# A change to a kernel

A Trainium2 kernel in Tile. Each change is traced through the code before it is run; then its result is given, and at the end why.

## The reference

~~~python
import numpy as np
import jax
import jax.numpy as jnp
def _softmax(x, axis=-1):
    return jax.nn.softmax(x, axis=axis)
def _gelu(x):
    return jax.nn.gelu(x, approximate=True)
def _silu(x):
    return jax.nn.silu(x)
def _sigmoid(x):
    return jax.nn.sigmoid(x)
def _layernorm(x, axis=-1, eps=1e-5):
    m = jnp.mean(x, axis=axis, keepdims=True)
    v = jnp.var(x, axis=axis, keepdims=True)
    return (x - m) / jnp.sqrt(v + eps)
def _scatter_add(tgt, idx, src, axis=0):
    return tgt.at[idx].add(src)
def _segment_sum(src, seg, n):
    return jax.ops.segment_sum(src, seg, n)
kernel_name = 'mk_adj_resnorm_d2_adj_512_050c91'
def setup_inputs(seed: int = 0):
    np.random.seed(seed)
    _w = jnp.asarray
    def _rec_inputs():
        import jax
        import jax.numpy as jnp
        _gk = jax.random.key(seed)
        x = -0.0002928 + 1 * jax.random.normal(jax.random.fold_in(_gk, 1), (3327, 512), jnp.float32)
        _a = jax.random.bernoulli(jax.random.fold_in(_gk, 2), 0.00961827, (3327, 3327))
        _af = _a.astype(jnp.float32)
        adj = _af
        return x, adj
    x, adj = _rec_inputs()
    def _L0_gnn_setup():
        import jax, jax.numpy as jnp
        import numpy as np
        N = 8192
        D = 512
        L = 2
        NEG_SLOPE = 0.01
        def _gat_layer(x, W, adj):
            proj = x @ W
            Wh, Ws = jnp.split(proj, 2, axis=-1)
            scores = Wh @ Ws.T
            a = jax.nn.softmax(scores, axis=-1) * adj
            out = a @ Wh
            out = out + x
            return jax.nn.leaky_relu(out, NEG_SLOPE)
        key = jax.random.key(seed)
        k1, k2, k3 = jax.random.split(key, 3)
        inputs = jax.random.normal(k1, (N, D), dtype=jnp.float32)
        adj = jax.random.randint(k2, (N, N), 0, 2).astype(jnp.float32)
        W_stack = jax.random.normal(k3, (L, D, 2 * D), dtype=jnp.float32) * (1.0 / np.sqrt(D))
        return {'inputs': inputs, 'adj': adj, 'W_stack': W_stack}
    _L0_gnn_all = _L0_gnn_setup()
    _L0_gnn_in = {k: v for k, v in _L0_gnn_all.items() if k in ('W_stack', )}
    del _L0_gnn_all
    def _L1_gnn_setup():
        import jax, jax.numpy as jnp
        import numpy as np
        def _bin_sign(v):
            return jnp.sign(v)
        def _bin_sign_z(v):
            return jnp.maximum(jnp.sign(v), 0.0)
        key = jax.random.key(seed)
        k1, k2, k3 = jax.random.split(key, 3)
        N, D_IN, D_OUT = (8192, 512, 512)
        x = jax.random.normal(k1, (N, D_IN), dtype=jnp.float32)
        support = jax.random.uniform(k2, (N, N), dtype=jnp.float32)
        weight = jax.random.normal(k3, (D_OUT, D_IN), dtype=jnp.float32)
        return {'x': x, 'support': support, 'weight': weight}
    _L1_gnn_all = _L1_gnn_setup()
    _L1_gnn_in = {k: v for k, v in _L1_gnn_all.items() if k in ('weight', )}
    del _L1_gnn_all
    return {
        "x": x,
        "adj": adj,
        "L0_gnn_W_stack": _L0_gnn_in["W_stack"],
        "L1_gnn_weight": _L1_gnn_in["weight"],
    }
def reference(x, adj, L0_gnn_W_stack, L1_gnn_weight):
    import jax
    import jax.numpy as jnp
    def _L0_gnn_ref(inputs, adj, W_stack):
        import jax, jax.numpy as jnp
        import numpy as np
        N = 8192
        D = 512
        L = 2
        NEG_SLOPE = 0.01
        def _gat_layer(x, W, adj):
            proj = x @ W
            Wh, Ws = jnp.split(proj, 2, axis=-1)
            scores = Wh @ Ws.T
            a = jax.nn.softmax(scores, axis=-1) * adj
            out = a @ Wh
            out = out + x
            return jax.nn.leaky_relu(out, NEG_SLOPE)
        x = inputs
        for l in range(W_stack.shape[0]):
            x = _gat_layer(x, W_stack[l], adj)
        return x
    def _L1_gnn_ref(x, support, weight):
        import jax, jax.numpy as jnp
        import numpy as np
        def _bin_sign(v):
            return jnp.sign(v)
        def _bin_sign_z(v):
            return jnp.maximum(jnp.sign(v), 0.0)
        bw = _bin_sign(weight)
        ba = _bin_sign_z(x)
        xw = ba @ bw.T
        out = support @ xw
        return jax.nn.relu(out)
    x = _layernorm(x + _L0_gnn_ref(x, adj, L0_gnn_W_stack), axis=-1)
    x = _layernorm(x + _L1_gnn_ref(x, adj, L1_gnn_weight), axis=-1)
    return x
_drawn_inputs = setup_inputs
def setup_inputs(seed=0):
    import zlib
    import numpy as np
    out = dict(_drawn_inputs(seed))
    spreads = {}
    factors = {}
    for name, (base, spread) in spreads.items():
        noise = np.random.default_rng([zlib.crc32(name.encode()), seed]).standard_normal(out[name].shape)
        drawn = base * np.exp(spread * noise) if base else spread * noise
        out[name] = jnp.asarray(drawn.astype(out[name].dtype))
    for name, factor in factors.items():
        out[name] = (out[name] * factor).astype(out[name].dtype)
    return out
~~~

## The kernel

This version passes the check below. Parts that the changes do not touch are left out, as marked.

~~~python
from contextlib import ExitStack
import concourse.bass as bass
import concourse.tile as tile
from concourse import mybir
from concourse.bass import ts
from concourse.masks import make_identity
from concourse._compat import with_exitstack
F32 = mybir.dt.float32
F16 = mybir.dt.float16
F8 = mybir.dt.float8e4
BF16 = mybir.dt.bfloat16
I32 = mybir.dt.int32
# ... lines 13 to 16 left out
P = 128
# ... lines 18 to 20 left out
HW = CW // 2
# ... lines 22 to 27 left out
QUADS = ((1, 2, 3, 4, 5), (1, 2, 3, 4, 5))
# ... lines 29 to 47 left out
):
    nc = tc.nc
    N, D = x.shape
    L = w_stack.shape[0]
# ... lines 52 to 55 left out
    NQ = NT // 2
# ... lines 57 to 69 left out
    keep = ctx.enter_context(tc.tile_pool(name="keep", bufs=1))
    ring = ctx.enter_context(tc.tile_pool(name="ring", bufs=2))
    ops = ctx.enter_context(tc.tile_pool(name="ops", bufs=2))
    small = ctx.enter_context(tc.tile_pool(name="small", bufs=4))
    ps_ch = ctx.enter_context(tc.tile_pool(name="ps_ch", bufs=3, space=PSUM))
    ps_acc = ctx.enter_context(tc.tile_pool(name="ps_acc", bufs=4, space=PSUM))
    ps_tr = ctx.enter_context(tc.tile_pool(name="ps_tr", bufs=1, space=PSUM))
    LOOK = 2 * NQ + 5
    SBUFS = LOOK + 4
    def slot(shape, dtype, name):
        return ring.tile(shape, dtype, tag="s", bufs=SBUFS, name=name)
# ... lines 81 to 101 left out
    deg = keep.tile([P, NQ, HW], F8, name="deg")
    nc.vector.memset(deg.rearrange("p g i -> p (g i)").bitcast(F32), 0.0)
    dull = keep.tile([P, 2 * HW], F8, name="dull")
# ... lines 105 to 112 left out
    adj_d = tc.dram_tile([NQ, P, NQ, 2, HW], F8, name="adj_d")
# ... lines 114 to 120 left out
    def load_rows(eng, dst, src, r):
        cut = r - r % 16
        engines = eng if isinstance(eng, tuple) else (eng,)
# ... lines 124 to 127 left out
    def load_laid(eng, dst, src, n):
        full = n // B
        cut = (n - full * B) // 16 * 16
        for a in range(P // B):
            if full:
                eng.dma_start(
# ... lines 134 to 136 left out
            for lo, hi in ((0, cut), (cut, n - full * B)):
                if lo < hi:
                    eng.dma_start(
# ... lines 140 to 150 left out
    def seven(lane, name, multiply, c11, c12, c21, c22):
        pool, tag = lane
        bank, held = {}, {}
# ... lines 154 to 157 left out
        def copied(i, b):
            if not held:
                two = slot([P, 2, HW], F32, f"h_{name}")
                held.update(zip(("p5", "u2"), (two[:, 0], two[:, 1])))
            nc.scalar.copy(held[i], bank[b])
# ... lines 163 to 167 left out
        return [
# ... lines 169 to 171 left out
            lambda: (product(3, "Y", False), add(c12, bank["Y"], held["u2"])),
            lambda: (product(7, "Z", False), add(c22, bank["Z"], held["p5"])),
# ... lines 174 to 178 left out
    def sums_by(eng, *of):
        return [
            lambda to=to, a=a, b=b, op=op: eng.tensor_tensor(to, a, b, op) for to, a, b, op in of
        ]
    def left_sums(a11, a12, a21, a22, s1, s2, s3, s4, eng=nc.vector):
        return sums_by(
            eng, (s1, a21, a22, ALU.add), (s2, s1, a11, ALU.subtract),
            (s3, a11, a21, ALU.subtract), (s4, a12, s2, ALU.subtract),
# ... lines 187 to 194 left out
        for w, _ in todo:
# ... lines 196 to 205 left out
        at = [
            ((i + 0.5) / len(part), n, do) if callable(do) else (do[0], n, do[1])
            for n, part in enumerate(lists) for i, do in enumerate(part)
        ]
        for _, _, do in sorted(at, key=lambda e: e[:2]):
# ... lines 211 to 229 left out
    def quad_sums(l, i, pair0, pair1):
# ... lines 231 to 234 left out
        held = [slot([P, 4, P], F32, f"xh{e}_{l}_{i}") for e in range(2)]
        at = {n: held[n // 4][:, n % 4] for n in range(6)}
# ... lines 237 to 240 left out
        def sub(to, a, b, eng=nc.gpsimd):
            eng.tensor_tensor(to, a, b, ALU.subtract)
        def add(to, a, b, eng=nc.gpsimd):
            eng.tensor_tensor(to, a, b, ALU.add)
# ... lines 245 to 317 left out
    def sums_w(l):
        wsum_of[l] = ops.tile([P, 4, 2, HD], F32, tag="gb", bufs=1, name=f"wsum_{l}")
# ... lines 320 to 340 left out
    def project(l, pre):
# ... lines 342 to 356 left out
        def transpose_first(lane, pair):
            pool, tag = lane
            if pair == 0:
                xTs[0] = pre.tile([P, KD, CW], F32, tag="xT", bufs=2, name=f"xT_{l}_0")
# ... lines 361 to 369 left out
        def transpose_x_begin(c):
            xTs[c] = pre.tile([P, KD, CW], F32, tag="xT", bufs=2, name=f"xT_{l}_{c}")
# ... lines 372 to 379 left out
        wa = pre.tile([P, KD, D], F32, tag="wa", bufs=1, name=f"wa_{l}")
# ... lines 381 to 395 left out
        m = pre.tile([P, KD, D], F32, tag="m", bufs=1, name=f"m_{l}")
        if l == 0:
            m_of[l] = [m[:, 0:2], m[:, 2:4]]
        msum = pre.tile([P, 4, 2, HD], F32, tag="msum", bufs=1, name=f"msum_{l}")
# ... lines 400 to 404 left out
        def keys(c, a, of):
# ... lines 406 to 409 left out
            def store():
                to = xs_d[l][q]
                eng = nc.sync if q // 2 in QUADS[l] else nc.gpsimd
                for raw in (A11, A12, A22):
                    eng.dma_start(out=to[:, raw], in_=of[raw])
                eng.dma_start(out=to[:, S1 : S2 + 1], in_=of["s12"])
                eng.dma_start(out=to[:, S4 : S3 + 1], in_=of["s34"])
# ... lines 417 to 494 left out
        def sums_m():
            of = left(*m_of[l])
            run(left_sums(
                *(of[i] for i in (A11, A12, A21, A22, S1, S2, S3, S4)),
                eng=nc.gpsimd if l else nc.vector,
# ... lines 500 to 565 left out
    def attention(l, att):
# ... lines 567 to 574 left out
        ga = ops.tile([P, 7, 2, HW], F32, tag="ga", bufs=1, name=f"ga_{l}")
        gb = ops.tile([P, 5, 2, HW], F32, tag="gb", bufs=1, name=f"gb_{l}")
# ... lines 577 to 588 left out
        def query_sums(c):
            def sub(r, a, b, eng=nc.vector):
                eng.tensor_tensor(extra(c, r), a, b, ALU.subtract)
# ... lines 592 to 629 left out
        def quad_scores(c, i):
            mine = halves_of(c)
            w = len(mine) * P
            for q in (2 * i, 2 * i + 1):
                for g in mine:
                    sc[g, q] = slot([P, 2, HW], F32, f"s_{l}_{g}_{q}")
            lo, hi = mine[0], mine[-1]
# ... lines 637 to 642 left out
            def fresh(n):
                at[n] = att.tile([P, w], F32, tag=n, bufs=1, name=f"q{n}_{l}_{c}_{i}")
# ... lines 645 to 673 left out
            for r, b, name in (
                (11, "P", "c10"), (8, "Q", "c21"), (23, "P", "c11"), (14, "Q", "c31"),
                (22, "Q", "u2"), (1, "P", "c30"), (25, "Q", "u3"), (20, "R", "c01"),
                (4, "P", "c20"), (13, "R", "c00"),
            ):
                got.append((place[r] + 0.03, lambda b=b, name=name: keep_as(b, name)))
            for r, b, name, other in (
                (16, "R", "c10", "c10"), (12, "P", "c31", "c31"), (9, "R", "c11", "c11"),
                (21, "Q", "c10", "c10"), (7, "P", "c00", "c00"), (24, "S", "u3", "u3"),
                (6, "P", "c01", "c01"), (5, "Q", "c01", "c01"), (15, "S", "c20", "c20"),
                (18, "P", "c21", "c21"), (2, "Q", "c11", "c11"), (10, "T", "c21", "c21"),
                (17, "V", "c30", "c30"), (0, "T", "c31", "c31"),
            ):
                got.append((
                    place[r] + 0.082, lambda name=name, b=b, other=other: out(name, b, other)
                ))
            got += [
                (place[21] + 0.09, lambda: seed("Q", "u2")),
                (place[6] + 0.09, lambda: more("c30")),
                (4.2, lambda: more("c00")),
            ]
            tops = [(g, q) for q in (2 * i, 2 * i + 1) for g in mine]
            for n, (g, q) in enumerate(tops):
                place_ = ((4.79, 5.49, 5.79, 6.49) if i < NQ // 2 - 1 else (4.35, 4.79, 5.35, 5.79))[n]
                got.append((place_, lambda g=g, q=q: maximum(g, q)))
            for at_, do in got:
                k = int(at_ // 1)
                early.setdefault(v + k, []).append((at_ - k, do))
        def maximum(i, q):
            t = sc[i, q]
            if q == NQ - 1 and pad:
                nc.vector.tensor_scalar(
                    t[:, 1], t[:, 1], there[:, 0:1], there[:, 1:2], ALU.mult, ALU.add
                )
            if q == 1:
                top[i] = att.tile([P, 2, HW], F32, tag=f"top{i % 2}", bufs=1,
                                  name=f"top_{l}_{i}")
                nc.vector.tensor_tensor(top[i], sc[i, 0], t, ALU.max)
            elif q > 1:
                nc.vector.tensor_tensor(top[i], top[i], t, ALU.max)
        def scores(c, q, s):
            if dense(c) and q // 2 in quads:
                if (q % 2, s) == (0, 0):
                    quad_scores(c, q // 2)
                return []
            mine = halves_of(c)
            if s == 0:
                for i in mine:
                    sc[i, q] = slot([P, 2, HW], F32, f"s_{l}_{i}_{q}")
            w = len(mine) * P
            lo, hi = sc[mine[0], q][:, :, :w], sc[mine[-1], q][:, :, HW - w :]
            c11, c21, c12, c22 = lo[:, 0], lo[:, 1], hi[:, 0], hi[:, 1]
            def copied(name, bank):
                ch[name] = att.tile([P, w], F32, tag=name, bufs=1, name=f"{name}_{l}_{c}_{q}")
                nc.scalar.copy(ch[name], ch[bank])
            def z1():
                product(c, q, "Z", A11, B11, True)
                ch["X"] = ps_ch.tile([P, w], F32, tag="ch", name=f"pX_{l}_{c}_{q}")
                nc.scalar.copy(ch["X"], ch["Z"])
            def y5():
                product(c, q, "Y", S1, T1, True)
                copied("p5", "Y")
            def z6():
                product(c, q, "Z", S2, T2, False)
                copied("u2", "Z")
            def y3():
                product(c, q, "Y", S4, B22, False)
            def add12():
                nc.vector.tensor_tensor(c12, ch["Y"], ch["u2"], ALU.add)
            def z7():
                product(c, q, "Z", S3, T3, False)
            def add22():
                nc.vector.tensor_tensor(c22, ch["Z"], ch["p5"], ALU.add)
            def x2():
                product(c, q, "X", A12, B21, False)
                nc.scalar.copy(c11, ch["X"])
            def z4():
                product(c, q, "Z", A22, T4, False)
                nc.scalar.copy(c21, ch["Z"])
            if s == 1:
# ... lines 754 to 760 stand in the diff
                    for i, plan in zip(mine, plans):
                        for (n, at), do in zip(plan, column_max(i)):
                            early.setdefault(v + n, []).append((at, do))
            if s == 0:
                return [(0.06, z1), (0.31, y5), (0.56, z6), (0.81, y3), (0.94, add12)]
            return [
                (0.02, z7), (0.15, add22), (0.35, x2), (0.68, z4),
            ] + [(0.62, lambda i=i: maximum(i, q)) for i in mine[1:]]
        def column_max(g):
            w = HW // B
            part = small.tile([P, w], F32, tag="mxq", bufs=1, name=f"mxq_{l}_{g}")
            quad = small.tile([P, P // B, w], F32, tag="mx4", bufs=1, name=f"mx4_{l}_{g}")
            whole = small.tile([P, w], F32, tag="mx", bufs=1, name=f"mx_{l}_{g}")
            t = top[g]
            folded, turned = t[:, 0], t[:, 1]
            copy = nc.vector.tensor_copy if g < 1 else nc.scalar.copy
            def offsets():
                off[g] = att.tile([P, HW], F32, tag="off", bufs=1, name=f"off_{l}_{g}")
                return off[g]
            def fold():
                nonlocal folded
                if g % 2:
                    folded = att.tile([P, HW], F32, tag="fold", bufs=1, name=f"fold_{l}_{g}")
                nc.vector.tensor_tensor(folded, t[:, 0], t[:, 1], ALU.max)
            def turn():
                nonlocal turned
                if g % 2:
                    turned = offsets()
                nc.vector.transpose(turned, folded)
                nc.vector.reduce_max(
                    part, turned.rearrange("p (r u) -> p r u", u=B), axis=AX.X
                )
            def across():
                for a in range(P // B):
                    copy(quad[:B, a], part[ts(a, B)])
                nc.vector.reduce_max(
                    whole[:B], quad[:B].rearrange("p a r -> p r a"), axis=AX.X
                )
            def along():
                for a in range(1, P // B):
                    copy(whole[ts(a, B)], whole[:B])
            def back():
                to = off[g] if g % 2 else offsets()
                nc.vector.transpose(
                    to.rearrange("p (r u) -> p r u", u=B),
                    whole.unsqueeze(2).to_broadcast([P, w, B]),
                )
                if half_cols(g)[1] < HW:
                    nc.vector.memset(to[:, half_cols(g)[1] :], -FAR)
            return fold, turn, across, along, back
        def load_adj(g, q):
            i0, n = half_cols(g)
            at = att.tile([P, 2, HW], F32, tag="adj", bufs=4, name=f"adj_{l}_{g}_{q}")
            adj[g, q] = at
            def some(j, m, w=HW):
                k = j * N + i0
                if k + m * N <= N * N:
                    return adjT.rearrange("j i -> (j i)")[k : k + m * N].rearrange(
                        "(j i) -> j i", i=N
                    )[:, :w]
                return adjT[j : j + m, i0 : i0 + w]
            j1, j2 = 2 * q * P, (2 * q + 1) * P
            r = rows(2 * q + 1)
            if r == P:
                nc.sync.dma_start(
                    out=at, in_=some(j1, 2 * P).rearrange("(a p) i -> p a i", p=P)
                )
                return
            nc.sync.dma_start(out=at[:, 0], in_=some(j1, P))
            cut = r - r % 16
            nc.sync.dma_start(out=at[:cut, 1], in_=some(j2, cut))
            nc.sync.dma_start(out=at[cut : r - 1, 1], in_=some(j2 + cut, r - 1 - cut))
            nc.sync.dma_start(out=at[r - 1 : r, 1, :n], in_=some(j2 + r - 1, 1, n))
            if n < HW:
                nc.sync.dma_start(out=at[r - 1 : r, 1, n:], in_=some(j2 + r - 2, 1)[:, n:])
            nc.sync.dma_start(out=at[r:, 1], in_=some(j2, P - r))
        def spread(g):
            nc.scalar.copy(beside[l][:, 0], off[g])
        def shift(g, q):
            s = sc[g, q]
            at = beside[l][:, 0:1]
            nc.vector.tensor_tensor(s, s, at.to_broadcast([P, 2, HW]), ALU.subtract)
        def exponential(g, q):
            if q == 0:
                total[g] = att.tile([P, 2, HW], F32, tag="total", name=f"total_{l}_{g}")
                nc.scalar.activation(total[g], sc[g, q], AF.Exp)
            nc.scalar.activation(sc[g, q], sc[g, q], AF.Exp)
        def running(g, q):
            if q > 0:
                nc.vector.tensor_tensor(total[g], total[g], sc[g, q], ALU.add)
        def masked(g, q):
            s = sc[g, q]
            nc.vector.tensor_tensor(s, s, adj[g, q], ALU.mult)
# ... lines 854 to 860 stand in the diff
            for a in range(2):
                nc.gpsimd.tensor_tensor(deg[:, g], deg[:, g], adj[g, q][:, a], ALU.add, saturate=False)
        def keep_blocks(g, q):
            nc.gpsimd.dma_start(out=adj_d[g][:, q], in_=adj.pop((g, q, "b")))
        def exact(g, q):
            at = adj.pop((g, q))
            i = g * NQ + q
            at = at.rearrange("p a i -> p (a i)")
            nc.vector.scalar_tensor_tensor(
                dull, at, 0.0, at, ALU.is_gt, ALU.not_equal, accum_out=cnt[:, i : i + 1],
                saturate=False,
            )
        def sums(g, q, s):
            t = att.tile([P, 3, P], F32, tag="as", bufs=3, name=f"as_{l}_{g}_{q}")
            a11, a21, a12, a22 = s[:, 0, :P], s[:, 0, P:], s[:, 1, :P], s[:, 1, P:]
            s2, s3, s4 = (t[:, i] for i in range(3))
            nc.gpsimd.tensor_tensor(s3, a11, a21, ALU.subtract)
            nc.gpsimd.tensor_tensor(a21, a21, a22, ALU.add)
            nc.gpsimd.tensor_tensor(s2, a21, a11, ALU.subtract)
            nc.gpsimd.tensor_tensor(s4, a12, s2, ALU.subtract)
            asum[g, q] = a11, a12, s2, s3, a21, s4, a22
        def load_ws(g, q):
            t = att.tile([P, 4, HD], F32, tag="ws", bufs=WS, name=f"ws_{l}_{g}_{q}")
            nc.sync.dma_start(out=t, in_=ws_d[l][q])
            ws[g, q] = t
        def values(g, q):
            sc.pop((g, q))
            a = asum.pop((g, q))
            t = ws.pop((g, q))
            w = wh[q]
            b = w[:, 0], w[:, 1], t[:, 1], t[:, 2], t[:, 0], w[:, 2], t[:, 3]
            if q == 0:
                acc[g] = [
                    ps_acc.tile([P, 2, HD], F32, tag="acc", name=f"acc_{l}_{g}_{i}")
                    for i in range(4)
                ]
            def one(i):
                nc.tensor.matmul(
                    acc[g][i // 2][:, i % 2], a[i], b[i],
                    start=(q == 0 and i % 2 == 0), stop=(q == NQ - 1), skip_group_check=True,
                )
            got = [((i + 0.5) / 7, lambda i=i: one(i)) for i in range(7)]
            if q == NQ - 1:
                got += [
                    (at, lambda i=i: take_out(g, i))
                    for i, at in ((1, 0.34), (3, 0.59), (5, 0.91), (6, 1.06))
                ]
            return got
        def take_out(g, i):
            def s(name):
                out_[name] = att.tile([P, HD], F32, tag=f"o{name}", bufs=1,
                                      name=f"o{name}_{l}_{g}")
                return out_[name]
            if i == 1:
                out_[g] = [
                    ring.tile([P, D], F32, tag="h", name=f"h_{l}_{t}") for t in half_tiles(g)
                ]
            lo, hi = (out_.get(g) or (None, None))
            if i == 1:
                nc.scalar.copy(s("p1"), acc[g][0][:, 0])
                nc.vector.tensor_tensor(lo[:, :HD], acc[g][0][:, 1], out_["p1"], ALU.add)
            elif i == 3:
                nc.vector.tensor_tensor(s("u2"), acc[g][1][:, 0], out_["p1"], ALU.add)
                nc.vector.tensor_tensor(s("u3"), acc[g][1][:, 1], out_["u2"], ALU.add)
            elif i == 5:
                c12 = lo[:, HD:]
                nc.vector.tensor_tensor(c12, acc[g][2][:, 0], out_["u2"], ALU.add)
                nc.vector.tensor_tensor(hi[:, HD:], acc[g][2][:, 0], out_["u3"], ALU.add)
                nc.vector.tensor_tensor(c12, acc[g][2][:, 1], c12, ALU.add)
            elif i == 6:
                nc.vector.tensor_tensor(hi[:, :HD], acc[g][3][:, 0], out_["u3"], ALU.add)
        def finish(g):
            sm = total[g][:, 0]
            nc.gpsimd.tensor_tensor(sm, sm, total[g][:, 1], ALU.add)
            pz = beside[l][:, 1].rearrange("p (i r) -> p i r", i=2)
            rz = small.tile([P, 2], F32, tag="rz", name=f"rz_{l}_{g}")
            hs = out_.pop(g)
            mine = half_tiles(g)
            held = {}
            def norm():
                for i in range(2):
                    nc.tensor.transpose(pz[:, i], sm[:, ts(i, P)], ident)
                nc.vector.reduce_sum(rz, pz, axis=AX.X)
                nc.vector.reciprocal(rz, rz)
            def fetch(i):
                t = mine[i]
                span = slice(t * P, t * P + rows(t))
                for name, src in (("xres", x1_d), ("x0", x)) if last else (("xres", x),):
                    xr = ring.tile([P, D], F32, tag="xr", name=f"{name}_{l}_{t}")
                    load_rows(nc.sync, xr, src[span, :], rows(t))
                    held[i, name] = xr
            def scaled(i):
                r = rows(mine[i])
                nc.vector.scalar_tensor_tensor(
                    hs[i][:r], hs[i][:r], rz[:r, i : i + 1], held[i, "xres"][:r],
                    ALU.mult, ALU.add,
                )
            def leaky(i):
                hh = hs[i]
                r = rows(mine[i])
                nc.vector.scalar_tensor_tensor(
                    hh[:r], hh[:r], NEG_SLOPE, hh[:r], ALU.mult, ALU.max
                )
            def stored(i):
                t, hh = mine[i], hs[i]
# ... lines 966 to 972 stand in the diff
                    scaled(i)
                leaky(i)
                stored(i)
            def statistics(i):
                t, hh = mine[i], hs[i]
                r = rows(t)
                st = small.tile([P, 6], F32, tag="bn", name=f"bn_{t}")
                nc.vector.bn_stats(st[:r], hh[:r])
                nc.vector.bn_aggr(mv[:r, t, :], st[:r])
            def signs(i):
                t, hh = mine[i], hs[i]
                r = rows(t)
                top_ = att.tile([P, HD], F16, tag="op1", bufs=1, name=f"ba_{t}")
                nc.vector.tensor_scalar(
                    top_[:r], hh[:r, HD:], mv[:r, t, 0:1], FIELD, ALU.is_gt, ALU.mult
                )
                if g < SOON:
                    to = att.tile([P, HD], F16, tag="ou2", bufs=1, name=f"pk_{t}")
                else:
                    to = packed(t)
                nc.vector.scalar_tensor_tensor(
                    to[:r], hh[:r, :HD], mv[:r, t, 0:1], top_[:r], ALU.is_gt, ALU.add
                )
                if g < SOON:
                    nc.gpsimd.dma_start(out=pk_d[:, t], in_=to)
            def sign(i):
                statistics(i)
                signs(i)
            fetch(0)
            wait = [lambda: None] if g == NQ - 2 else []
            if not last:
                fetch(1)
                return wait + [
                    norm, lambda: scaled(0), lambda: residual(0), lambda: scaled(1),
                    lambda: residual(1),
                ]
            if g < NQ - 3:
                return [
                    norm, lambda: scaled(0), lambda: leaky(0),
                    lambda: (stored(0), fetch(1)), lambda: statistics(0), lambda: signs(0),
                    lambda: scaled(1), lambda: leaky(1), lambda: stored(1),
                    lambda: statistics(1), lambda: signs(1),
                ]
            return wait + [
                norm, lambda: residual(0), lambda: sign(0), lambda: fetch(1), lambda: None,
                lambda: residual(1), lambda: sign(1),
            ] if g < NQ - 1 else [
                norm, lambda: residual(0), lambda: (sign(0), fetch(1)),
                lambda: residual(1), lambda: sign(1),
            ]
        if last:
            wts = {}
            def load_weight(k):
                wts[k] = ring.tile([P, D], F32, tag="h", name=f"wT_{k}")
                nc.sync.dma_start(out=wts[k], in_=weightT[ts(k, P), :])
            for k in range(KD):
                early[4 * k - 24] = [(0.9, lambda k=k: load_weight(k))]
                early[4 * k - 22] = [(0.7, lambda k=k: binary_weight(k, wts.pop(k)))]
            for n, do in enumerate(checks):
                early.setdefault(NQ * SOON + 2 + n, []).append((0.66, do))
            n0, n1 = len(ahead) - LOOK + 1, len(steps)
            some = part(0, 0, SOON) + part(0, SOON, EARLY)
            for n, e in enumerate(some):
                at = n * (n1 - n0) / len(some)
                early.setdefault(n0 + int(at), []).append(
                    (0.15 + 0.75 * (at - int(at)), lambda e=e: aggregate(*e))
                )
            early.setdefault(n1 - 2, []).append((0.9, lambda: constants(0, NT - 2)))
            for n in range(3):
                early.setdefault(n1 - 4 + n, []).append((0.95, lambda n=n: load_h(n)))
        else:
            end = len(ahead) - LOOK
            parts = []
            for i in range(2 * KD):
                h, t = divmod(i, KD)
                early[end - 22 + 2 * i] = [(0.9, lambda h=h, t=t: load_w_laid(l + 1, h, t))]
                early.setdefault(end - 6 + i, []).append(
                    (0.75, lambda h=h, t=t: turn_w(l + 1, h, t))
                )
            def begin_m():
                m_of[l + 1] = [
                    ops.tile([P, 2, D], F32, tag="xs", name=f"m{e}_{l + 1}") for e in range(2)
                ]
            early[end + 3] = [(0.9, lambda: load_w(l + 1, 0))]
            n = len(steps) - end - 3
            early[end + 2] = [(0.2, begin_m)]
            for i, do in enumerate(product_m(l + 1, ch_lane)):
                early.setdefault(end + 3 + i * n // (KD * KD), []).append(
                    (0.3 + 0.4 * (i % 2), do)
                )
            early.setdefault(end + 7, []).append((0.6, lambda: parts.extend(sums_w(l + 1))))
            def turn_first(a):
                if a == 0:
                    x_first[l + 1] = ops.tile(
                        [P, KD, CW], F32, tag="ga", bufs=1, name=f"xT_{l + 1}_0"
                    )
                turn_x(x_first[l + 1], a, laid.pop(0))
            def load_first(a):
                laid.append(slot([P, P // B, P], F32, f"xr_{l + 1}_{a}"))
                load_laid(nc.sync, laid[-1], x1_d[ts(a, P), :], P)
            def keys_of_first(a):
                of, todo = key_sums(l + 1, a, a, x_first[l + 1])
                run(todo)
                keys_first[l + 1, a] = of, []
            laid, n = [], len(steps)
            for a in range(CT):
                early.setdefault(n - 9 + a, []).append((0.9, lambda a=a: load_first(a)))
                early.setdefault(n - 4 + a // 2, []).append((0.45, lambda a=a: turn_first(a)))
            for a in range(CT // 2):
                early.setdefault(n - 2, []).append((0.6 + a / 10, lambda a=a: keys_of_first(a)))
            for i in range(4):
                early.setdefault(end + 7 + i, []).append((0.65, lambda: parts.pop(0)()))
        first = NQ * (NQ - 3) - 4
        mine = [i for i, e in enumerate(steps) if e[1] % L == l]
        late = [i for i in mine if i >= first][::-1]
        alone = list(range(11 - LOOK, -2, 2))
        room = [i for i, e in enumerate(steps[:first]) if e[1] % L != l and 3 <= e[1] < 10]
        places = alone + [
            room[n * len(room) // (len(late) - len(alone))] for n in range(len(late) - len(alone))
        ]
        blocks = {i: steps[i] for i in mine if i < first}
        blocks.update({i: steps[j] for i, j in zip(places, late)})
        later, after = [], []
        for v in range(-LOOK - 4, len(steps)):
            u = v + LOOK
            if 0 <= v + WS - 1 < len(steps):
                load_ws(*steps[v + WS - 1])
            if 0 <= v + 4 < len(steps):
                load_adj(*steps[v + 4])
            if v + 4 in blocks and (v + 4 < 0 or blocks[v + 4] != steps[v + 4]):
                load_adj(*blocks[v + 4])
            if 0 <= u + 2 < len(ahead):
                c, q, h = ahead[u + 2]
                if h == 0:
                    load_xs(c, q)
            if u == -4:
                load_gs(0, 0, 7)
            c, i = divmod(u, 2 * NQ)
            if 0 <= c < NC - 1 and 22 <= i < 25:
                load_gs(c + 1, 2 * i - 44, 1 if i == 24 else 2)
            if dense(c) and i == 0 and quads:
                for n, at, do in query_sums(c):
                    early.setdefault(v + n, []).append((at, do))
            work, after = after, []
            if 0 <= c < NC - 1 and i == 2 * NQ - 1:
                work += [
                    (at, lambda c=c, n=n: load_gs(c + 1, n)) for n, at in ((5, 0.43), (6, 0.8))
                ]
            if 0 <= v + 3 < len(steps):
# ... lines 1122 to 1134 stand in the diff
                    (0.6, lambda: narrow(*of)), (0.61, lambda: degrees(*of)),
                    (0.66, lambda: exact(*of)),
                ]
                after.append((0.5, lambda of=of: keep_blocks(*of)))
            if later and (last or v + 2 not in blocks or len(later) > 5 - v % NQ // 2):
                work += [(0.8, later.pop(0))]
            if 0 <= u < len(ahead):
                work += scores(*ahead[u])
            if v >= 0:
                work += values(*steps[v])
            work += early.get(v, [])
            for _, do in sorted(work, key=lambda e: e[0]):
                do()
            if v >= 0 and steps[v][1] == NQ - 1:
                later += finish(steps[v][0])
            if last:
                load_products(v)
        if not last:
            for do in later:
                do()
            return
        some = part(1, 0, EARLY) + part(2, 0, EARLY)
        for n, do in enumerate(later):
            do()
            for e in some[20 * n : 20 * n + 20]:
                aggregate(*e)
        finale(att)
    JL = 4
    NS = -(-NQ // JL)
    SOON = NQ - 3
    EARLY = NQ - 1
    pk, ah, po, whole = {}, {}, {}, {}
    def packed(t):
        return pk[t // 4][:, t % 4]
    def load_products(v):
        n = v - NQ * SOON - NQ
        if n == -1:
            for j in (5, 6):
                pk[j] = slot([P, 4, HD], F16, f"pk_{j}")
            if rows(NT - 1) < P:
                nc.gpsimd.memset(packed(NT - 1), 0.0)
        if 0 <= n < SOON:
            if n % 2 == 0:
                pk[n // 2] = pk.get(n // 2) or slot([P, 4, HD], F16, f"pk_{n // 2}")
            a = n % 2 * 2
            nc.sync.dma_start(
                out=pk[n // 2][:, a : a + 2], in_=pk_d[:, 2 * n : 2 * n + 2]
            )
        n = v - NQ * (NQ - 2) - 5
        if 0 <= n < NS:
            load_aggregate(0, n)
        n = v - NQ * NQ + 3 * NS
        if 0 <= n < 3 * NS:
            load_aggregate(1 + n // NS, n % NS)
    def part(g, lo, hi):
        if g == NQ - 1:
            return [(g, p, a, e) for e in range(2) for p in range(lo, hi) for a in range(2)]
        return [(g, p, a, e) for p in range(lo, hi) for a in range(2) for e in range(2)]
    def load_aggregate(g, s):
        n = min(JL, NQ - s * JL)
        t = slot([P, JL, 2, HW], F8, f"ahl_{g}_{s}")
        nc.sync.dma_start(out=t[:, :n], in_=adj_d[g][:, s * JL : s * JL + n])
        for p in range(n):
            ah[g, s * JL + p] = t[:, p]
    def aggregate(g, p, a, e):
        if (p, a, e) == (0, 0, 0):
            pool, tag = tr_lane if g % 4 == 3 else ch_lane
            if g == NQ - 1:
                po[g] = [pool.tile([P, HW], F32, tag=tag, name=f"agg_{g}_{k}") for k in range(2)]
            else:
                whole[g] = pool.tile([P, 2, HW], F32, tag=tag, name=f"agg_{g}")
                po[g] = [whole[g][:, 0], whole[g][:, 1]]
        begin = (p, a) == (0, 0) and (e == 0 or g == NQ - 1)
        nc.tensor.matmul(
            po[g][e], packed(2 * p + a)[:, ts(e, P)], ah[g, p][:, a],
            start=begin, stop=(p, a) == (NQ - 1, 1), skip_group_check=True,
        )
    r_of, h_of, pw, out_of, late = {}, {}, {}, {}, {}
    def constants(lo, hi):
        if lo == 0:
            late["nmr"] = small.tile([P, NT], F32, tag="nmr", bufs=1, name="nmr")
            late["near"] = small.tile([P, 1], F32, tag="near", bufs=1, name="near")
# ... lines 1217 to 1232 left out
    def checks_of():
        def exact_all():
            late["bad"] = small.tile([P, 2], F32, tag="bad", bufs=1, name="bad")
# ... lines 1236 to 1249 left out
        def across():
            flag = small.tile([1, 1], F32, tag="flag", bufs=1, name="flag")
            late["flag"] = small.tile([1, 1], I32, tag="flag_i", bufs=1, name="flag_i")
# ... lines 1253 to 1258 left out
    def finale(att):
# ... lines 1260 to 1328 left out
        work = [(3.6, lambda: cut(2)), (3.72, lambda: part_two(2))]
        for g in range(3, NQ):
            todo = part(g, 0, NQ)
            work += [
# ... lines 1333 to 1335 left out
            if g + 1 < NQ:
                work += [
                    (g + s / NS, lambda g=g, s=s: load_aggregate(g + 1, s)) for s in range(NS)
                ]
            if g < g0:
                work += [(g + 1.0, lambda g=g: cut(g)), (g + 1.06, lambda g=g: part_two(g))]
        for t in range(NT):
            at = first + gap * t
            at = {NT - 6: NQ - 1.46, NT - 4: NQ - 0.52, NT - 3: NQ - 0.38}.get(t, at)
            if t % 2 == 0 and t >= 6:
                work.append((at - 2.0, lambda t=t: load_h(t // 2)))
            if t >= 4:
                work.append((min(at - 1.0, g0), lambda t=t: standard(t)))
            if t < NT - 2:
                work += [
# ... lines 1351 to 1355 left out
        work += [
# ... lines 1357 to 1360 left out
        work.append((g0 - 1.4, lambda: flagged.append(
            nc.values_load(late["flag"][0:1, 0:1], min_val=0, max_val=2 * CW)
        )))
        for _, do in sorted(work, key=lambda e: e[0]):
# ... lines 1365 to 1377 left out
        with cmp.Else():
            for t in range(NT):
# ... lines 1380 to 1408 left out
                h = h_of[t] = att.tile([P, D], F32, tag="adj", bufs=4, name=f"hf_{t}")
# ... lines 1410 to 1414 left out
    for l in range(L):
        with tc.tile_pool(name=f"pre{l}", bufs=1, reuse_waits="tile") as pre:
            with tc.manual_schedule():
                project(l, pre)
        with tc.tile_pool(name=f"att{l}", bufs=2, reuse_waits="tile") as att:
# ... lines 1420 to 1447 left out
~~~

## The check

Each version is built for the chip and then run in the instruction-level simulator with its race detector on. The run must end, and the outputs must be finite and agree with the reference within bounds. A version can fail by a data race, a semaphore race, a deadlock, NaN or inf, wrong values, a read of memory that it has not written, or a refusal by the build. The simulator fills memory that was never written with NaN and refuses most reads of bytes that still belong to an earlier tile. Tile gives a tile its slot at its first write; tiles of one tag take their slots in the order in which the code first writes them, while other ready work may be reordered; a deadlock over slots is found when the kernel is built. The race detector takes semaphore waits and drains, with what follows from them, as order. Queue order serves between TensorE's matmuls and transposes, except in the row-tile case below; on another engine it does not order a compute instruction's write after an earlier compute instruction's read, whatever the distance. It also counts as data races, when nothing orders them, two engines on one PSUM bank and 32-partition quadrant, reads included; two matmuls from different row tiles of one tiling mode into one bank and quadrant; and two Pool instructions in which different Q7 cores both read or both write the same 16 partitions, the cores being counted from each operand's start partition. A wait on an engine's compute instruction covers its earlier compute instructions. Most reads of SBUF or PSUM bytes last written under another tensor's name are refused, padding included.

## Change 1, to the kernel above

~~~diff
--- before.py
+++ after.py
@@ -754,7 +754,7 @@
                 after.append((-0.05, lambda: maximum(mine[0], q)))
                 if q == NQ - 1:
                     plans = [
-                        ((1, -0.04), (1, 0.2), (1, 0.6), (2, 0.16), (2, 0.17)) if mine[0] == 0
+                        ((1, -0.04), (1, 0.2), (1, 0.97), (2, 0.16), (2, 0.17)) if mine[0] == 0
                         else ((1, -0.04), (1, 0.2), (1, 0.7), (2, 0.02), (2, 0.3)),
                         ((2, 0.68), (5, 0.83), (6, 0.83), (7, 0.83), (8, 0.83)),
                     ]
@@ -854,7 +854,7 @@
             sums(g, q, s)
         def narrow(g, q):
             t = adj[g, q, "b"] = att.tile(
-                [P, 2, HW], F8, tag="adj_b", bufs=2, name=f"ab_{l}_{g}_{q}"
+                [P, 2, HW], F8, tag="adj_b", bufs=3, name=f"ab_{l}_{g}_{q}"
             )
             nc.scalar.copy(t, adj[g, q], saturate=False)
         def degrees(g, q):
@@ -966,7 +966,8 @@
                 r = rows(t)
                 span = slice(t * P, t * P + r)
                 if last:
-                    nc.vector.tensor_tensor(hh[:r], hh[:r], held[i, "x0"][:r], ALU.add)
+                    eng = nc.gpsimd if g < NQ - 3 else nc.vector
+                    eng.tensor_tensor(hh[:r], hh[:r], held[i, "x0"][:r], ALU.add)
                 load_rows(nc.gpsimd, h_d[span, :] if last else x1_d[span, :], hh, r)
             def residual(i):
                 if last:
@@ -1122,13 +1123,12 @@
                 s3 = steps[v + 3]
                 if not any(s3):
                     work.append((-0.02, lambda: spread(0)))
-                at = 0.12 if v >= 0 else 0.33 if v < -2 else 0.45
-                work += [(0.0, lambda: shift(*s3)), (at, lambda: exponential(*s3))]
+                work += [(0.25, lambda: shift(*s3)), (0.75, lambda: exponential(*s3))]
                 if s3[1] == NQ - 1 and s3[0] + 1 < NQ:
                     work.append((0.9, lambda: spread(s3[0] + 1)))
             if 0 <= v + 2 < len(steps):
                 s2 = steps[v + 2]
-                work += [(0.2, lambda: running(*s2)), (0.48, lambda: masked(*s2))]
+                work += [(0.475, lambda: running(*s2)), (0.48, lambda: masked(*s2))]
             if v + 2 in blocks:
                 of = blocks[v + 2]
                 work += [
~~~

### Trace

1. Hunks in order.
 - Plan for `mine[0] == 0`: `across` moves from (1, 0.6) to (1, 0.97). It touches SBUF tiles `part`, `quad`, `whole`.
 - `narrow`: tag `adj_b` goes from 2 to 3 slots of [128, 2, HW] F8.
 - `stored`, layer `last`: the add of `x0` moves to Pool when g < NQ-3.
 - `shift` moves from 0.0 to 0.25. `exponential` moves from 0.12/0.33/0.45 to 0.75. They touch `sc`, `total` and PSUM `beside[l][:, 0]`.
 - `running` moves from 0.2 to 0.475; `masked` stays at 0.48.

2. Sizes: N = 3327 gives 26 tiles of 128 rows, so NQ = 13, LOOK = 31 and SBUFS = 35. The last tile has 127 rows. A half has two tiles of P columns, so HW = 256.

3. Does `across` still fall between `turn` and `along`? For c = 0, q = 12, s = 1 the index u is 25, so v = -6. `fold` and `turn` run at v = -5 (-0.04, 0.2), `across` at v = -5 (0.97), `along` and `back` at v = -4 (0.16, 0.17). `part` is written in `turn` by `nc.vector.reduce_max` and read later in `across`; `quad[:B]` and `whole[:B]` are written in `across` before `along` reads `whole[:B]`. `spread(0)` needs `any(s3)` false, which is v = -3 at -0.02, after `back`. The order holds.

4. Do the one-slot tags `mxq`, `mx4`, `mx`, `off` meet half 1 early? Its `turn` is at (5, 0.83), v = -1, and allocates `off` there. Half 0's `off` was read by `spread(0)` at v = -3, and its `whole` by `back` at v = -4. The write order per tag is unchanged, and no later read of half 0's tiles follows the reuse.

5. `adj_b`: a tile is written by `narrow` at 0.6 and popped by `keep_blocks`, placed in `after` for the next trip at 0.5. One more slot only relaxes the wait. Growth is 2*256 = 512 bytes per partition. The other tiles of the pools are partly left out, so the total cannot be formed; this remains a small risk.

6. Pool add: `eng.tensor_tensor(hh[:r], hh[:r], held[i, "x0"][:r], ALU.add)`. `hh` comes from `ring.tile(... tag="h")` and `x0` from `ring.tile(... tag="xr")`, both fp32 in SBUF. The Trainium skill's PSUM page bars GpSimd from PSUM only, so the operands are legal. `fetch(i)` loads `x0` because `last` holds. For g < 10 every tile has 128 rows, and all operands start at partition 0, so each core handles its own partitions.

7. Neighbours of the Pool add: VectorE `leaky` writes `hh` before it, the h_d DMA and `bn_stats` read it after. These are whole tile dependencies across engines, for which Tile emits semaphores. Could `xr` with two slots deadlock? `fetch(0)` takes both slots with `xres` and `x0`. `fetch(1)` stands after `stored(0)` in the same lambda, and `scaled(0)` came earlier. So the reload waits on Pool's add and a VectorE read that both precede it in the code, with no backward edge. The next write of an `h` slot likewise waits on the store and on `signs`, traced earlier.

8. Is `shift` still before the next `spread`? With s3 = (g, 12), `shift` is at 0.25 and `spread(g + 1)` at 0.9 of that trip; the next trip's `shift` of (g+1, 0) is at 0.25. At v = -3, `spread(0)` is at -0.02. For even g = 2c, `back` runs at v = 26c-4 (0.3) and `spread` at 26c-4 (0.9). Values are right. `norm` uses column 1 of the same tensor; by the PSUM page a start flag clears bits, not data, so column 0 survives, and same-bank accesses of one tensor by different engines are serialized by Tile.

9. Does `exponential` at 0.75 reach its readers in time? It handles step v+3 on trip v; `running` and `masked` handle that step on trip v+1. At v = -3 it writes `total[0]` and `sc[0,0]`; `masked` for it is at v = -2. For q = 0, `total[g]` is written from shifted scores before the in-place exponential. On the last trip with s3, (12, 12), `running` follows one trip later.

10. Could `running` now add masked values? 0.475 sorts before 0.48, so `total[g], sc[g, q], ALU.add` precedes `s, s, adj[g, q], ALU.mult`. For (g, 12) it runs two trips before `finish(g)` reads `total[g]`. `total` has two slots; at (g+1, 0) the slot taken belonged to g-1, whose `norm` transposes read it about a half earlier. That closes by the code's order.

11. Does `exact` at 0.66 pop `adj` before `masked` at 0.48? No; neither moved. Nothing between 0.0 and 0.25 or up to 0.75 reads `sc` of step v+3: its maxima and offsets were finished, as `spread` shows.

12. Forecast: no certain fault. The riskiest new access is Pool's in-place add on `hh` between `leaky` and `bn_stats`, closed by both being traced accesses of one tile in program order. The tight pair 0.475/0.48 keeps the sum unmasked. What remains is the unseen space total and the left-out lines. A pass is expected.

Verdict before the run: it passes the check (chance of passing: 88 in 100).

### Result

The version passed the check. It also gave the right result on a Trainium2 chip.

## Why change 1 passed

A near version produced NaN or inf:

~~~text
NonfiniteError: rz_1_0_12586 has 126 nonfinite elements, 98.4375%
~~~

From that version to this one:

~~~diff
--- before.py
+++ after.py
@@ -1129,5 +1129,5 @@
             if 0 <= v + 2 < len(steps):
                 s2 = steps[v + 2]
-                work += [(0.56, lambda: running(*s2)), (0.48, lambda: masked(*s2))]
+                work += [(0.475, lambda: running(*s2)), (0.48, lambda: masked(*s2))]
             if v + 2 in blocks:
                 of = blocks[v + 2]
~~~

`running` adds `sc[g, q]` into `total[g]`, and `masked` then multiplies the same tile in place by `adj[g, q]`. The reference applies softmax first and `* adj` after it, so the denominator must be unmasked. The work list is sorted by its first number and emitted in that order. With 0.475 before 0.48, the sum reads the plain exponentials, and Tile orders the later in-place write after that read.

The near version had `running` at 0.56, after `masked` at 0.48. Tile then ordered the add faithfully after the product, so no race arose, only wrong data. For q > 0, `total` received exponentials already multiplied by an adjacency with density about 0.0096. Only q == 0 stayed unmasked, because `exponential` writes `total[g]` itself. The offset makes each query's largest term about one. Where that term is masked and the rest underflow, the sum is zero and `nc.vector.reciprocal(rz, rz)` gives inf. This fits the message's `rz_1_0` (layer 1, g = 0). That the sums are exactly zero is likely, since the message does not print them.

The deciding rule comes from the code: sort keys set program order, and `masked` overwrites its input.

The other moves keep their order too: `shift` 0.25 precedes `exponential` 0.75, and `across` 0.97 precedes the next trip's `along`.

The trace in hindsight. The forecast was right. Step 10 decided it: "0.475 sorts before 0.48", with the sum taken before the in-place mask. It did not follow the reverse order to a zero denominator.

Step 8 is false for c = 0: "For even g = 2c, `back` runs at v = 26c-4 (0.3)" and "`spread` at 26c-4 (0.9)". There `back` is at v = -4, 0.17, and `spread(0)` at v = -3, -0.02; the formula holds from c = 1.

Step 12 ranks the Pool add as riskiest; the near run shows a failure at the pair 0.475/0.48 instead.

Step 5's space total and step 8's "same-bank accesses of one tensor" rest on left-out lines. The result settles that the third `adj_b` slot fits and the build accepts the Pool add; the version was also right on a chip.

To carry over. When sort keys of emitted work are changed around an in-place product, check that every reader of the old value is still emitted before it; automatic dependencies then preserve whichever order the code gives, right or wrong.
